# A change to a kernel

A Trainium2 kernel in Tile for eight cores. Each change is traced through the code before it is run; then its result is given, and at the end why.

## The reference

~~~python
import numpy as np
import jax
import jax.numpy as jnp
def _softmax(x, axis=-1):
    return jax.nn.softmax(x, axis=axis)
def _gelu(x):
    return jax.nn.gelu(x, approximate=True)
def _silu(x):
    return jax.nn.silu(x)
def _sigmoid(x):
    return jax.nn.sigmoid(x)
def _layernorm(x, axis=-1, eps=1e-05):
    m = jnp.mean(x, axis=axis, keepdims=True)
    v = jnp.var(x, axis=axis, keepdims=True)
    return (x - m) / jnp.sqrt(v + eps)
def _scatter_add(tgt, idx, src, axis=0):
    return tgt.at[idx].add(src)
def _segment_sum(src, seg, n):
    return jax.ops.segment_sum(src, seg, n)
kernel_name = 'mk_adaln_d1_jaxref_r8_2682d9'
def setup_float32(seed: int=0):
    np.random.seed(seed)
    _w = jnp.asarray
    def _L0_attn_setup():
        import jax, jax.numpy as jnp
        import numpy as np
        DIM_IN, DIM_K, DIM_V, NH = (128, 128, 128, 16)
        DK, DV = (DIM_K // NH, DIM_V // NH)
        key = jax.random.key(0)
        kx, kq, kk, kv = jax.random.split(key, 4)
        x = jax.random.normal(kx, (4, 256, DIM_IN), dtype=jnp.float32)
        Wq = jax.random.normal(kq, (DIM_K, DIM_IN), dtype=jnp.float32) / np.sqrt(DIM_IN)
        Wk = jax.random.normal(kk, (DK, DIM_IN), dtype=jnp.float32) / np.sqrt(DIM_IN)
        Wv = jax.random.normal(kv, (DV, DIM_IN), dtype=jnp.float32) / np.sqrt(DIM_IN)
        return {'x': x, 'Wq': Wq, 'Wk': Wk, 'Wv': Wv}
    _L0_attn_in = _L0_attn_setup()
    def _L0_ffn_setup():
        import jax, jax.numpy as jnp
        import numpy as np
        TOP_K = 2
        key = jax.random.key(0)
        ks = jax.random.split(key, 6)
        B, T, H, E, F = (2, 256, 128, 8, 512)
        s = 0.02
        return {'hidden_states': jax.random.normal(ks[0], (B, T, H), dtype=jnp.float32), 'router_w': jax.random.normal(ks[1], (E, H), dtype=jnp.float32) * s, 'w1': jax.random.normal(ks[2], (E, F, H), dtype=jnp.float32) * s, 'b1': jax.random.normal(ks[3], (E, F), dtype=jnp.float32) * s, 'w2': jax.random.normal(ks[4], (E, H, F), dtype=jnp.float32) * s, 'b2': jax.random.normal(ks[5], (E, H), dtype=jnp.float32) * s}
    _L0_ffn_in = _L0_ffn_setup()
    _L0_c = _w((lambda *s: np.random.randn(*s).astype(np.float32) * 0.05)(8, 128))
    _L0_wmod = _w((lambda *s: np.random.randn(*s).astype(np.float32) * 0.05)(128, 6 * 128) * 128 ** (-0.5))
    _d = {'L0_attn_x': _L0_attn_in['x'], 'L0_attn_Wq': _L0_attn_in['Wq'], 'L0_attn_Wk': _L0_attn_in['Wk'], 'L0_attn_Wv': _L0_attn_in['Wv'], 'L0_ffn_router_w': _L0_ffn_in['router_w'], 'L0_ffn_w1': _L0_ffn_in['w1'], 'L0_ffn_b1': _L0_ffn_in['b1'], 'L0_ffn_w2': _L0_ffn_in['w2'], 'L0_ffn_b2': _L0_ffn_in['b2'], 'L0_c': _L0_c, 'L0_wmod': _L0_wmod}
    _x0 = _d['L0_attn_x']
    _d['L0_attn_x'] = jax.random.normal(jax.random.fold_in(jax.random.key(0), 1), (8, 512, 128), dtype=_x0.dtype)
    del _x0
    return _d
def reference_float32(L0_attn_x, L0_attn_Wq, L0_attn_Wk, L0_attn_Wv, L0_ffn_router_w, L0_ffn_w1, L0_ffn_b1, L0_ffn_w2, L0_ffn_b2, L0_c, L0_wmod):
    def _L0_attn_ref(x, Wq, Wk, Wv):
        import jax, jax.numpy as jnp
        import numpy as np
        DIM_IN, DIM_K, DIM_V, NH = (128, 128, 128, 16)
        DK, DV = (DIM_K // NH, DIM_V // NH)
        B, S, _ = x.shape
        scale = 1.0 / np.sqrt(DK)
        q = (x @ Wq.T).reshape(B, S, NH, DK).transpose(0, 2, 1, 3)
        k = x @ Wk.T
        v = x @ Wv.T
        dist = jnp.einsum('bhqd,bkd->bhqk', q, k) * scale
        dist = jax.nn.softmax(dist, axis=-1)
        att = jnp.einsum('bhqk,bkd->bhqd', dist, v)
        return att.transpose(0, 2, 1, 3).reshape(B, S, DIM_V)
    def _L0_ffn_ref(hidden_states, router_w, w1, b1, w2, b2):
        import jax, jax.numpy as jnp
        import numpy as np
        TOP_K = 2
        x = hidden_states
        router_logits = jnp.einsum('bth,eh->bte', x, router_w)
        topk_values, topk_indices = jax.lax.top_k(router_logits, TOP_K)
        topk_weights = jax.nn.softmax(topk_values.astype(jnp.float32), axis=-1).astype(x.dtype)
        h1 = jnp.einsum('bth,efh->btef', x, w1) + b1
        h1 = jax.nn.gelu(h1, approximate=False)
        expert_outputs = jnp.einsum('btef,ehf->bteh', h1, w2) + b2
        gather_idx = topk_indices[..., None]
        topk_expert_outputs = jnp.take_along_axis(expert_outputs, gather_idx, axis=2)
        mixed_output = jnp.sum(topk_expert_outputs * topk_weights[..., None], axis=2)
        return mixed_output
    x = L0_attn_x
    mod = (_silu(L0_c) @ L0_wmod).reshape(L0_c.shape[0], 6, 1, -1)
    sa, ca, ga, sb, cb, gb = (mod[:, 0], mod[:, 1], mod[:, 2], mod[:, 3], mod[:, 4], mod[:, 5])
    ga = (2 * (ga >= 0) - 1) * jnp.maximum(jnp.abs(ga), 0.25)
    gb = (2 * (gb >= 0) - 1) * jnp.maximum(jnp.abs(gb), 0.25)
    h = _layernorm(x, axis=-1) * (1 + ca) + sa
    x = x + ga * _L0_attn_ref(h, L0_attn_Wq, L0_attn_Wk, L0_attn_Wv)
    h = _layernorm(x, axis=-1) * (1 + cb) + sb
    x = x + gb * _L0_ffn_ref(h, L0_ffn_router_w, L0_ffn_w1, L0_ffn_b1, L0_ffn_w2, L0_ffn_b2)
    return x
_drawn_inputs = setup_float32
def setup_float32(seed=0):
    import zlib
    import numpy as np
    out = dict(_drawn_inputs(seed))
    spreads = {}
    factors = {'L0_ffn_router_w': 6.366,
     'L0_ffn_w1': 6.052,
     'L0_ffn_b1': 8.0,
     'L0_ffn_w2': 5.951,
     'L0_ffn_b2': 8.0}
    for name, (base, spread) in spreads.items():
        noise = np.random.default_rng([zlib.crc32(name.encode()), seed]).standard_normal(out[name].shape)
        drawn = base * np.exp(spread * noise) if base else spread * noise
        out[name] = jnp.asarray(drawn.astype(out[name].dtype))
    for name, factor in factors.items():
        out[name] = (out[name] * factor).astype(out[name].dtype)
    return out
def setup_inputs():
    return {k: jnp.asarray(v).astype(jnp.bfloat16) for k, v in setup_float32(0).items()}
def reference(**inputs):
    out = reference_float32(**{k: v.astype(jnp.float32) for k, v in inputs.items()})
    return jax.tree.map(lambda v: v.astype(jnp.bfloat16), out)
~~~

## The kernel

This version passes the check below. Parts that the changes do not touch are left out, as marked.

~~~python
import dataclasses
import math
from contextlib import ExitStack, nullcontext
from concourse import mybir
import concourse.bass as bass
from concourse.masks import make_identity
from concourse.replica_groups import get_cc_xor_peer_info
AF = mybir.ActivationFunctionType
ALU = mybir.AluOpType
BF = mybir.dt.bfloat16
F32 = mybir.dt.float32
I32 = mybir.dt.int32
# ... lines 13 to 16 left out
def input_shard_spec():
    cores = ("core_a", "core_b", "hbm")
    return {"L0_attn_x": (cores, None, None), "L0_c": (cores, None)}
def kernel(tc, ins, outs):
    nc = tc.nc
    out = outs[0]
    with (
        tc.tile_pool(name="const", bufs=1) as cp,
        tc.tile_pool(name="work", bufs=1) as wp,
        tc.tile_pool(name="pp", bufs=6) as pp,
        tc.tile_pool(name="dp", bufs=1, space=bass.MemoryType.DRAM) as dp,
        tc.tile_pool(name="ps_av", bufs=1, space=bass.MemoryType.PSUM) as ps_av,
        tc.tile_pool(name="ps_mm", bufs=1, space=bass.MemoryType.PSUM) as ps_mm,
        tc.tile_pool(name="ps_sc", bufs=3, space=bass.MemoryType.PSUM) as ps_sc,
    ):
        def mm_tile():
            return ps_mm.tile([128, 512], F32, name="mm")
        def av_tile():
            return ps_av.tile([128, 512], F32, name="av")
# ... lines 36 to 56 stand in the diff
            nc.sync.dma_start(out=b2n[:], in_=ins["L0_ffn_b2"][:, :])
            w1t0 = cp.tile([128, 8, 512], BF, name="w1t0")
            w2t0 = cp.tile([128, 4, 8, 128], BF, name="w2t0")
            b1z = cp.tile([128, 8, 512], BF, name="b1z")
            ident = cp.tile([128, 128], BF, name="ident")
            make_identity(nc, ident[:])
            wqT = cp.tile([128, 152], BF, name="wqT")
            nc.gpsimd.memset(wqT[:, 128:152], 0.0)
            wkT = cp.tile([128, 128], BF, name="wkT")
            nc.gpsimd.memset(wkT[:], 0.0)
            vz = cp.tile([128, 4, 48], BF, name="vz")
            nc.gpsimd.memset(vz[:], 0.0)
            nc.gpsimd.memset(vz[:, :, 24:25], 1.0)
            epsc = cp.tile([128, 1], F32, name="epsc")
            nc.gpsimd.memset(epsc[:], EPS)
            identf = cp.tile([128, 128], F32, name="identf")
            nc.gpsimd.tensor_copy(identf[:], ident[:])
# ... lines 74 to 79 left out
            pidx = cp.tile([128, 1], I32, name="pidx")
# ... lines 81 to 98 left out
            w1r = ins["L0_ffn_w1"].rearrange("e f z -> (e f) z")
            w1o = w1t0[:].rearrange("p e f -> p (e f)").unsqueeze(1)
            for i in range(2):
                nc.sync.dma_start_transpose(out=w1o[:, :, 2048 * i:2048 * i + 2048], in_=w1r[2048 * i:2048 * i + 2048, :])
            nc.sync.dma_start(out=b1z[127:128, :, :], in_=ins["L0_ffn_b1"].rearrange("(o e) f -> o e f", o=1))
            w2r = ins["L0_ffn_w2"].rearrange("e h f -> (e h) f")
# ... lines 105 to 108 left out
            for a in range(2):
                base = wmod[:, 256 + 16 * a:256 + 16 * a + 128]
                nc.gpsimd.tensor_copy(
                    wg16[:, a, :].rearrange("p (g h d) -> p g h d", g=4, h=2),
                    dataclasses.replace(base, ap=[base.ap[0], [32, 4], [8, 2], [1, 16]]))
            mv = wp.tile([128, 4, 2], F32, name="mv1")
            rs1 = wp.tile([128, 4], F32, name="rs1")
            lnv = wp.tile([128, 4], F32, name="lnv")
            xn = wp.tile([128, 4, 128], BF, name="xn")
            hT = wp.tile([128, 512], BF, name="hT")
            kT = wp.tile([128, 512], BF, name="kT")
            qall = wp.tile([128, 4, 512], BF, name="qall")
            qT = [qall[:, j, :] for j in range(4)]
            def stats(t):
# ... lines 123 to 203 stand in the diff
                return [
                    lambda k=k, g=g: nc.tensor.matmul(
                        tl[g // 2][:, 512 * (g % 2) + 256 * k:512 * (g % 2) + 256 * k + 256],
                        lhsT=kT[32 * g:32 * g + 32, 128 * (2 * ktp + k):128 * (2 * ktp + k) + 128],
# ... lines 208 to 217 stand in the diff
            def av_mm(u, pav, ps):
                j, ktp = (u % 8) // 2, u % 2
                a, hh = divmod(j, 2)
                return [
                    lambda kt=kt, g=g: nc.tensor.matmul(
                        pav[32 * g:32 * g + 32, 256 * a:256 * a + 256],
                        lhsT=vz[:, kt, 16 - 16 * hh:48 - 16 * hh],
                        rhs=ps[g // 2][:, 512 * (g % 2) + 256 * (kt % 2):512 * (g % 2) + 256 * (kt % 2) + 256],
                        start=(hh == 0 and kt == 0), stop=(hh == 1 and kt == 3),
# ... lines 227 to 235 stand in the diff
                for i, t in enumerate((qT[0], kT[:])):
                    nc.gpsimd.tensor_tensor(sqs[i][:], t, t, op=ALU.mult)
            def t_norms(o):
                for t in range(4):
                    for i in range(2):
                        nc.tensor.matmul(o[:, 32 * t + 16 * i:32 * t + 16 * i + 16], lhsT=sqs[i][:, 128 * t:128 * t + 128], rhs=ones16[:, 16 * i:16 * i + 16], start=True, stop=True)
            def t_norms_max(o):
                v = o.rearrange("p (t i h) -> p i t h", t=4, i=2)
                for i in range(2):
                    nc.vector.tensor_reduce(nmx[:, i:i + 1], v[:, i, :, :], axis=mybir.AxisListType.XY, op=ALU.max)
            def t_flag():
                p = mm_tile()
                spin(p, 512)
# ... lines 249 to 252 left out
                nc.vector.tensor_reduce(top[:].unsqueeze(2), p[0:1, 0:256].rearrange("p (i t) -> p i t", i=2), axis=mybir.AxisListType.X, op=ALU.max)
                qk = wp.tile([1, 1], F32, name="qk")
                nc.vector.tensor_tensor(qk[:], top[:, 0:1], top[:, 1:2], op=ALU.mult)
                unsafe = wp.tile([1, 1], I32, name="unsafe")
# ... lines 257 to 259 left out
            def t_load(unsafe):
                engs = [mybir.EngineType.PE, mybir.EngineType.Activation, mybir.EngineType.DVE]
                flag = nc.values_load(unsafe[0:1, 0:1], engines=engs, min_val=0, max_val=1, skip_runtime_bounds_check_because="it is the result of a comparison")
# ... lines 263 to 268 left out
            tmod = cp.tile([128, 1], I32, name="tmod")
# ... lines 270 to 274 left out
            def guard(flag, pav):
                with tc.If(flag > 0):
                    m = mm_tile()
                    ptb = m[:].bitcast(BF)[:, 0:128]
                    pt = [pp.tile([128, 1024], BF, name="p") for _ in range(2)]
# ... lines 280 to 282 left out
                    qf_ = qall[:].rearrange("p j q -> p (j q)")
                    vwf = vw[:].rearrange("p k d -> p (k d)")
                    kzf = kz[:].rearrange("p g k -> p (g k)")
                    rows = [slice(32 * g, 32 * g + 32) for g in range(4)]
                    def half_(g):
                        return slice(512 * (g % 2), 512 * (g % 2) + 512)
                    with tc.tile_critical(sync_engine=mybir.EngineType.DVE):
                        te, ve, ae = nc.tensor, nc.vector, nc.scalar
                        with te.Fori(0, 16) as n:
# ... lines 292 to 295 left out
                            te.transpose(ptb, nm[:], ident[:]).then_inc(sT, 1)
# ... lines 297 to 300 left out
                        with te.Fori(0, 2) as a, te.Fori(0, 2) as hh, te.Fori(0, 2) as ktp:
                            done = a * 16 + hh * 8 + ktp * 4
                            for g in range(4):
                                te.wait_ge(sA, done + g)
                                score(g, ktp * 256, a * 1024 + hh * 512)
                            te.wait_ge(sA, done + 4)
                            for k in range(2):
                                for g in range(4):
                                    o = 512 * (g % 2) + 256 * k
                                    te.matmul(pav[:, bass.ds(a * 256, 256)], lhsT=vwf[:, bass.ds(ktp * 480 + (240 * k + 112 - 32 * g) - hh * 16, 128)], rhs=pt[g // 2][:, o:o + 256], start=False, stop=False, skip_group_check=True).then_inc(sT, 1)
# ... lines 311 to 314 left out
                        def spread():
                            for g in range(4):
                                ve.tensor_copy(kz[rows[g], g, :], kT[rows[g], :]).then_inc(sV, 1)
                        ve.memset(kz[:], 0.0).then_inc(sV, 1)
                        ve.memset(vw[:], 0.0).then_inc(sV, 1)
                        ve.memset(pav[:, 0:512], 0.0).then_inc(sV, 1)
                        ve.wait_ge(sV, 3)
                        spread()
                        ve.tensor_copy(vw[:, :, 112:121], vz[:, :, 16:25]).then_inc(sV, 1)
                        with ve.Fori(0, 16) as n:
# ... lines 325 to 328 left out
                            ve.tensor_scalar(nm[:].rearrange("p (g d) -> p g d", g=4)[:, :, 8:9], rm[:].unsqueeze(2), -1.0, None, op0=ALU.mult).then_inc(sV, 1)
                            ve.wait_ge(sT, n * 5 + 5)
                            q_ = qf_[:, bass.ds(n * 128, 128)]
                            ve.scalar_tensor_tensor(q_, q_, low[:], ptb, op0=ALU.mult, op1=ALU.add).then_inc(sV, 1)
                        ve.wait_ge(sV, 104)
                        ve.tensor_scalar(kT[:], kT[:], one8[:], None, op0=ALU.add).then_inc(sV, 1)
                        ve.wait_ge(sV, 105)
                        spread()
                        with ae.Fori(0, 8) as i:
                            for g in range(4):
                                ae.wait_ge(sT, i * 16 + (82 + 2 * g))
                                ae.activation(pt[g // 2][:, half_(g)], m[:], AF.Exp, scale=SCALE).then_inc(sA, 1)
                        for i in range(2):
                            for g in range(4):
                                ae.wait_ge(sT, 210 + 8 * i + 2 * g)
                                ae.activation(pexp[8 + i][g // 2][:, half_(g)], m[:], AF.Exp, scale=SCALE).then_inc(sA, 1)
            gate16 = cp.tile([128, 2], F32, name="gate16")
            gbc = cp.tile([128, 1], F32, name="gbc")
            cb1 = cp.tile([128, 1], F32, name="cb1")
            sb_ = cp.tile([128, 1], F32, name="sb_")
            qb = cp.tile([128, 128], BF, name="qb")
            qf = cp.tile([128, 128], F32, name="qf")
            dgb = cp.tile([128, 128], F32, name="dgb")
            gbB = cp.tile([128, 128], F32, name="gbB")
            rwT = cp.tile([128, 8], F32, name="rwT")
# ... lines 354 to 390 stand in the diff
                nc.vector.tensor_copy(md[:], p[:, 0:5])
                nc.vector.tensor_scalar(cb1[:], md[:, 4:5], 1.0, None, op0=ALU.add)
                g3 = md[:, 0:3]
                sgn = wp.tile([128, 3], F32, name="sgn")
                nc.vector.tensor_scalar(sgn[:], g3, 0.0, 2.0, op0=ALU.is_ge, op1=ALU.mult)
                ngm = wp.tile([128, 3], F32, name="ngm")
                nc.vector.tensor_scalar(ngm[:], g3, -1.0, 0.25, op0=ALU.mult, op1=ALU.max)
                mag = wp.tile([128, 3], F32, name="mag")
# ... lines 399 to 407 stand in the diff
                nc.vector.tensor_scalar(gate16[:], gm[:], 1.0, None, op0=ALU.add)
                nc.vector.tensor_copy(gbc[:], gt[:, 2:3])
                nc.vector.tensor_copy(sb_[:], md[:, 3:4])
                nc.vector.tensor_scalar(qf[:], econ[:], cb1[:], None, op0=ALU.mult)
                nc.vector.tensor_copy(qf[:, 127:128], sb_[:])
                nc.vector.tensor_copy(qb[:], qf[:])
                nc.vector.tensor_scalar(dgb[:], identf[:], gbc[:], None, op0=ALU.mult)
# ... lines 415 to 422 stand in the diff
                p = mm_tile()
                spin(p, 256)
                nc.tensor.matmul(p[:, 0:128], lhsT=onesf[:], rhs=dgb[:], start=True, stop=True)
                nc.tensor.matmul(p[:, 128:136], lhsT=qf[:], rhs=rwT[:], start=True, stop=True)
                t_norms(p[:, 256:384])
                nc.vector.tensor_copy(gbB[:], p[:, 0:128])
                nc.vector.tensor_copy(rwQ[:], p[:, 128:136])
                t_norms_max(p[:, 256:384])
                nc.vector.tensor_tensor(b2r[0:8, :], b2n[:], gbB[0:8, :], op=ALU.mult)
            def t_w2(e):
                nc.gpsimd.tensor_tensor(
                    w2T[:, e, :, :], w2t0[:, :, e, :],
                    gbB[:].unsqueeze(1).to_broadcast([128, 4, 128]), op=ALU.mult)
            def t_w1(e, p=None, c0=0, c1=512, o=0):
                if p is None:
                    p = mm_tile()[:]
                    spin(p, 512)
                nc.tensor.matmul(p[:, o:o + c1 - c0], lhsT=qb[:], rhs=w1t0[:, e, c0:c1], start=True, stop=True)
                return lambda: nc.vector.tensor_tensor(w1T[:, e, c0:c1], p[:, o:o + c1 - c0], b1z[:, e, c0:c1], op=ALU.add)
# ... lines 442 to 447 left out
            def post_evac(h, pav, a):
                nc.vector.tensor_scalar(accS[h][:, a, :], pav[:, 256 * a:256 * a + 256], gate16[:, a:a + 1], None, op0=ALU.mult)
            mid = {}
            def post1(h, pt):
                pb = pt.bitcast(BF)[:, 0:512]
                pv = pb.rearrange("p (t g a q) -> p t g a q", t=2, g=4, a=2)
                for t in range(2):
                    for a in range(2):
                        nc.tensor.transpose(pv[:, t, :, a, :], accS[h][:, a, 128 * t:128 * t + 128], ident[:])
# ... lines 457 to 459 left out
                nc.vector.reciprocal(rec[:].unsqueeze(2), ph[:, :, 8:9])
                yield
                at = wp.tile([128, 32, 8], F32, name=f"at{h}")
                nc.vector.tensor_tensor(at[:], ph[:, :, 0:8], rec[:].unsqueeze(2).to_broadcast([128, 32, 8]), op=ALU.mult)
                yield
                nc.vector.tensor_tensor(
                    x1[h][:].rearrange("p a b -> p (a b)"), at[:].rearrange("p a b -> p (a b)"),
                    xt[:, 2 * h:2 * h + 2, :].rearrange("p a b -> p (a b)"), op=ALU.add)
# ... lines 468 to 472 left out
                for t in range(2):
                    nc.vector.bn_aggr(mv2[:, t, :], sts[t][:])
                ve = wp.tile([128, 2], F32, name=f"ve{h}")
                nc.vector.tensor_scalar(ve[:], mv2[:, :, 1], EPS, None, op0=ALU.add)
# ... lines 477 to 479 left out
            def post1b(h):
                mv2, rs = mid[h]
                for t in range(2):
                    nc.vector.tensor_scalar(xn2f[h][:, t, 0:127], x1[h][:, t, 0:127], mv2[:, t, 0:1], rs[:, t:t + 1], op0=ALU.subtract, op1=ALU.mult)
            def post2(h, pt):
                for t in range(2):
                    nc.tensor.transpose(pt[:, 128 * t:128 * t + 128], xn2f[h][:, t, :], identf[:])
                yield
                nc.vector.tensor_copy(xTf[h][:], pt[:, 0:256])
                yield
                nc.vector.tensor_copy(xTb[h][:], pt[:, 0:256])
            def post3(h, pt):
                for t in range(2):
                    nc.tensor.matmul(pt[:, 8 * t:8 * t + 8], lhsT=xTf[h][:, 128 * t:128 * t + 128], rhs=rwQ[:], start=True, stop=True)
                yield
                lg = pt[:, 0:16].rearrange("p (a b) -> p a b", a=2)
# ... lines 496 to 501 left out
                nc.vector.tensor_tensor(df[:].unsqueeze(2), mx[:, :, 1:2], mx[:, :, 0:1], op=ALU.subtract)
# ... lines 503 to 507 left out
            def post3w(h):
# ... lines 509 to 511 left out
                ws = [wp.tile([128, 2, 8], F32, name=f"wk{h}_{k}") for k in range(2)]
                e1 = wp.tile([128, 2], F32, name=f"e1{h}")
                nc.vector.tensor_scalar(e1[:], tw[:], 1.0, None, op0=ALU.add)
                for k in range(2):
                    nc.vector.tensor_tensor(
                        eqs[k][:], iot[:].unsqueeze(1).to_broadcast([128, 2, 8]),
                        ixf[:, :, k:k + 1].to_broadcast([128, 2, 8]), op=ALU.is_equal)
                nc.vector.reciprocal(w01[:, :, 0], e1[:])
                yield
                nc.vector.tensor_tensor(w01[:, :, 1], w01[:, :, 0], tw[:], op=ALU.mult)
                for k in range(2):
                    nc.vector.tensor_tensor(ws[k][:], eqs[k][:], w01[:, :, k:k + 1].to_broadcast([128, 2, 8]), op=ALU.mult)
                    yield
                nc.vector.tensor_tensor(wts[h][:], ws[0][:], ws[1][:], op=ALU.add)
                yield
                nc.vector.tensor_copy(wb[h][:, :, 0:8], wts[h][:])
            def run(*gens):
                gens = list(gens)
                while gens:
                    for g in list(gens):
# ... lines 532 to 536 left out
            def post4(h, pt):
                ptb = pt.bitcast(BF)
                for t in range(2):
                    nc.tensor.transpose(ptb[:, 128 * t:128 * t + 128], wb[h][:, t, :], ident[:])
                yield
                nc.vector.tensor_copy(wbT[h][:], ptb[:, 0:256])
            def post5(h, pt):
                for t in range(2):
                    nc.tensor.matmul(pt[:, 128 * t:128 * t + 128], lhsT=wbT[h][:, 128 * t:128 * t + 128], rhs=b2r[:], start=True, stop=True)
                yield
                for t in range(2):
                    src = acc if (h, t) == (1, 0) else x1
                    nc.vector.tensor_tensor(acc[h][:, t, :], pt[:, 128 * t:128 * t + 128], src[h][:, t, :], op=ALU.add)
# ... lines 550 to 554 left out
            def moe_a(i):
                h, lo, hi, es = units[i]
                n = 128 * (hi - lo)
                blocks = [(e, ft) for e in es for ft in range(4)]
                ph = sc_tile()
                for k, (e, ft) in enumerate(blocks):
                    nc.tensor.matmul(ph[:, n * k:n * k + n], lhsT=w1T[:, e, 128 * ft:128 * ft + 128], rhs=xTb[h][:, 128 * lo:128 * hi], start=True, stop=True)
# ... lines 562 to 565 left out
                for k, (e, ft) in enumerate(blocks):
                    for t in range(lo, hi):
                        ges[(h, t, e, ft)] = g_[:, n * k + 128 * (t - lo):n * k + 128 * (t - lo) + 128]
            def o_tile():
                nb[0] += 1
                return (mm_tile if nb[0] % 2 else av_tile)()[:]
            filler = []
            odd = wp.tile([128, 128], F32, name="odd")
            def moe_b(i, also=None):
                h, lo, hi, es = units[i]
                jobs = [(e, t) for e in es for t in range(lo, hi)]
                if i > 12:
                    kinds = {13: (av_tile, sc_tile), 14: (sc_tile, mm_tile), 15: (av_tile, sc_tile)}[i]
# ... lines 579 to 582 left out
                def stt(k, e, t):
                    dst = outb[:, 2 * h + t, :] if e == 7 else acc[h][:, t, :]
                    src = x1 if e == 0 and (h, t) == (1, 0) else acc
                    if (h, t) == (1, 1) and e % 2:
                        if e == 1:
                            nc.vector.tensor_scalar(odd[:], po[k], wts[h][:, t, e:e + 1], None, op0=ALU.mult)
                        else:
                            nc.vector.scalar_tensor_tensor(odd[:], po[k], wts[h][:, t, e:e + 1], odd[:], op0=ALU.mult, op1=ALU.add)
                        if e == 7:
                            nc.vector.tensor_tensor(dst, acc[h][:, t, :], odd[:], op=ALU.add)
                        return
                    nc.vector.scalar_tensor_tensor(dst, po[k], wts[h][:, t, e:e + 1], src[h][:, t, :], op0=ALU.mult, op1=ALU.add)
                for k, (e, t) in enumerate(jobs):
                    for ft in range(4):
                        nc.tensor.matmul(po[k], lhsT=ges.pop((h, t, e, ft)), rhs=w2T[:, e, ft, :], start=(ft == 0), stop=(ft == 3))
# ... lines 598 to 608 left out
            pavs = {}
            def spun(n):
                p = mm_tile()
                for i in range(n):
                    spin(p, 512)
                return p[:]
            def do_w1(e):
                t_w1(e)()
            def with_w1(n, e, half, f):
                p = spun(n)
                ev = t_w1(e, p, 256 * half, 256 * half + 256, 256)
                f(p)
                ev()
            def post3_0():
                p = spun(1)
                ev = [t_w1(7, p, 0, 256, 256), t_w1(6, p, 256, 384, 128)]
                run(post3(0, p))
# ... lines 626 to 632 stand in the diff
                5: [lambda: open_cc(), lambda: flags.append(t_flag())],
                6: [lambda: flags.append(t_load(flags.pop())), lambda: do_w1(0)],
                7: [lambda: do_w1(1)],
                8: [lambda: guard(flags[0], pavs[0]), lambda: post_evac(0, pavs[0], 0), lambda: post_evac(0, pavs[0], 1), lambda: do_w1(2)],
                9: [lambda: with_w1(1, 3, 0, lambda p: run(post1(0, p))), lambda: post1b(0)],
                10: [lambda: do_w1(4)],
                11: [lambda: do_w1(5)],
                12: [lambda: with_w1(1, 3, 1, lambda p: run(post2(0, p)))],
                13: [lambda: post_evac(1, pavs[1], 0), post3_0],
            }
            for e in range(8):
                misc[5 + e].append(lambda e=e: t_w2(e))
            parts = [(0, 2), (2, 3), (3, 4)]
# ... lines 646 to 651 left out
            def open_cc():
                ccs.append(stack.enter_context(tc.collective(replica_groups=[list(range(8))], shared_outs=[e_[:] for e_ in ev], sems=3)))
            def deliver(i):
                cc = ccs[0]
                lo, hi = parts[i]
                for arm in tc.SwitchCoreId([mybir.EngineType.Pool], n=128):
# ... lines 658 to 664 left out
                            tot += bin(get_cc_xor_peer_info(base + s, s).peer_dma_mask).count("1")
                        cc.wait_inc(cc.sems[i], tot, acquire=[ev[i][:]])
                    else:
                        peer = get_cc_xor_peer_info(arm.logical, r)
                        cc.remote_dma(
                            ev[0][:, r, :] if i == 0 else ev[i][r, :, :], outb[:, lo:hi, :].rearrange("p a b -> p (a b)"),
                            remote_sem=cc.sems[i], pid=peer.peer_pid, routing_id=peer.peer_routing_id, dma_engine_mask=peer.peer_dma_mask)
                if i == 0:
                    o = out[:, 0:256, :].rearrange("r (p t) d -> p r (t d)", t=2)
                    nc.sync.dma_start(out=o[:, 0, :], in_=outb[:, 0:2, :].rearrange("p t d -> p (t d)"))
                    nc.sync.dma_start(out=o[:, 1:8, :], in_=ev[0][:, 1:8, :])
                else:
                    rows = slice(128 + 128 * i, 256 + 128 * i)
# ... lines 678 to 697 stand in the diff
                3: lambda p: post2(1, p),
                4: lambda p: post3(1, p),
                9: lambda p: post4(1, p),
                10: lambda p: post5(1, p),
            }
            with tc.manual_schedule(engines={mybir.EngineType.DVE}):
                nc.scalar.preload_act_table_set("gelu_and_others")
                av(14, pavs[1])
                moe_a(0)
                p = mm_tile()[:]
                evs = [t_w1(7, p, 256, 512, 256), t_w1(6, p, 384, 512, 128)]
                run(post3w(0))
                for f in evs:
                    f()
                moe_a(1)
                av(15, pavs[1])
                moe_a(2)
                p = o_tile()
                f4, f5, f1 = post4(0, p), post5(0, p[:, 256:512]), post1(1, av_tile()[:])
                next(f4)
                post_evac(1, pavs[1], 1)
# ... lines 719 to 736 left out
        with ExitStack() as stack, tc.manual_schedule(engines={mybir.EngineType.PE, mybir.EngineType.Activation, mybir.EngineType.Pool}):
            body(stack)
~~~

## The check

Each version is built for the chip and then run in the instruction-level simulator with its race detector on. The run must end, and the outputs must be finite and agree with the reference within bounds. A version can fail by a data race, a semaphore race, a deadlock, NaN or inf, wrong values, a read of memory that it has not written, or a refusal by the build. The simulator fills memory that was never written with NaN and refuses most reads of bytes that still belong to an earlier tile. Tile gives a tile its slot at its first write; tiles of one tag take their slots in the order in which the code first writes them, while other ready work may be reordered; a deadlock over slots is found when the kernel is built.

## Change 1, to the kernel above

~~~diff
--- before.py
+++ after.py
@@ -36,21 +36,21 @@
         def sc_tile():
             return ps_sc.tile([128, 1024], F32, name="sc")
         def body(stack):
+            c_col = cp.tile([128, 1], BF, name="c_col")
+            nc.scalar.dma_start(out=c_col[:], in_=ins["L0_c"][0:1, :].rearrange("o p -> p o"))
             nc.scalar.preload_act_table_set("natural_log_exp_and_others")
             xt = cp.tile([128, 4, 128], BF, name="xt")
             x_d = ins["L0_attn_x"][0]
             nc.sync.dma_start(out=xt[:, 0:2, :], in_=x_d[0:256, :].rearrange("(p t) d -> p t d", t=2))
-            c_col = cp.tile([128, 1], BF, name="c_col")
-            nc.sync.dma_start(out=c_col[:], in_=ins["L0_c"][0:1, :].rearrange("o p -> p o"))
             wmod = cp.tile([128, 768], BF, name="wmod")
             nc.sync.dma_start(out=wmod[:], in_=ins["L0_wmod"][:, :])
-            nc.sync.dma_start(out=xt[:, 2:4, :], in_=x_d[256:512, :].rearrange("(t p) d -> p t d", t=2))
+            wq = cp.tile([128, 128], BF, name="wq")
+            nc.sync.dma_start(out=wq[:], in_=ins["L0_attn_Wq"][:, :])
             wk = cp.tile([8, 128], BF, name="wk")
             nc.sync.dma_start(out=wk[:], in_=ins["L0_attn_Wk"][:, :])
-            wq = cp.tile([128, 128], BF, name="wq")
-            nc.sync.dma_start(out=wq[:], in_=ins["L0_attn_Wq"][:, :])
             wv = cp.tile([8, 128], BF, name="wv")
             nc.sync.dma_start(out=wv[:], in_=ins["L0_attn_Wv"][:, :])
+            nc.sync.dma_start(out=xt[:, 2:4, :], in_=x_d[256:512, :].rearrange("(t p) d -> p t d", t=2))
             rw = cp.tile([8, 128], BF, name="rw")
             nc.sync.dma_start(out=rw[:], in_=ins["L0_ffn_router_w"][:, :])
             b2n = cp.tile([8, 128], BF, name="b2n")
@@ -123,81 +123,84 @@
                 st = wp.tile([128, 6], F32, name=f"st1{t}")
                 nc.vector.bn_stats(st[:], xt[:, t, :])
                 return st
-            def rstd(a):
-                s = slice(2 * a, 2 * a + 2)
+            def rstd(lo, hi):
+                s = slice(lo, hi)
                 nc.scalar.activation(lnv[:, s], mv[:, s, 1], AF.Ln, bias=epsc[:])
                 nc.scalar.activation(rs1[:, s], lnv[:, s], AF.Exp, scale=-0.5)
             def norm(t):
                 nc.vector.tensor_scalar(xn[:, t, :], xt[:, t, :], mv[:, t, 0:1], rs1[:, t:t + 1], op0=ALU.subtract, op1=ALU.mult)
             def spin(o, n):
                 nc.tensor.matmul(o[:, 0:n], lhsT=warm[:, 0:128], rhs=warm[:, 0:n], start=True, stop=True)
-            def proj(o, w, half):
-                nc.tensor.matmul(o, lhsT=w, rhs=hT[:, 256 * half:256 * half + 256], start=True, stop=True)
+            def proj(o, w, lo, hi):
+                nc.tensor.matmul(o, lhsT=w, rhs=hT[:, lo:hi], start=True, stop=True)
             def wqv(j):
                 return wqT[:, 8 * j:8 * j + 128]
+            def xpose(p, t, k):
+                nc.tensor.transpose(p[:].bitcast(BF)[:, 128 * k:128 * k + 128], xn[:, t, :], ident[:])
+            def modul(p, lo, hi):
+                nc.vector.tensor_scalar(hT[:, lo:hi], p[:].bitcast(BF)[:, 0:hi - lo], ca1[:], sa[:], op0=ALU.mult, op1=ALU.add)
+            sa = cp.tile([128, 1], F32, name="sa")
+            ca1 = cp.tile([128, 1], F32, name="ca1")
+            wvT = cp.tile([128, 8], BF, name="wvT")
+            msk = wp.tile([128, 1], F32, name="msk")
+            pm8 = wp.tile([128, 1], I32, name="pm8")
             with tc.manual_schedule(engines={mybir.EngineType.DVE}):
                 warm = cp.tile([128, 512], BF, name="warm")
                 nc.vector.memset(warm[:], 0.0)
                 pj = sc_tile()
-                for i in range(14):
+                for i in range(13):
                     spin(pj[:], 256)
-                st = [stats(t) for t in range(2)]
+                st0 = stats(0)
                 nc_ = wp.tile([128, 1], F32, name="nc_")
                 nc.vector.tensor_scalar(nc_[:], c_col[:], -1.0, 80.0, op0=ALU.mult, op1=ALU.min)
-                for t in range(2):
-                    nc.vector.bn_aggr(mv[:, t, :], st[t][:])
+                nc.vector.bn_aggr(mv[:, 0, :], st0[:])
                 ec = wp.tile([128, 1], F32, name="ec")
                 nc.scalar.activation(ec[:], nc_[:], AF.Exp)
-                rstd(0)
+                rstd(0, 1)
+                st1_ = stats(1)
                 ec1 = wp.tile([128, 1], F32, name="ec1")
                 nc.vector.tensor_scalar(ec1[:], ec[:], 1.0, None, op0=ALU.add)
+                nc.vector.bn_aggr(mv[:, 1, :], st1_[:])
+                rstd(1, 2)
                 rc = wp.tile([128, 1], F32, name="rc")
                 nc.vector.reciprocal(rc[:], ec1[:])
                 sc = wp.tile([128, 1], BF, name="sc")
                 nc.vector.tensor_tensor(sc[:], rc[:], c_col[:], op=ALU.mult)
-                for t in range(2):
-                    norm(t)
+                norm(0)
                 pm, pw = mm_tile(), av_tile()
                 pwb = pw[:].bitcast(BF)
+                pt = [sc_tile(), sc_tile()]
                 for i in range(2):
                     nc.tensor.matmul(pm[:, i:i + 1], lhsT=wmod[:, 128 * i:128 * i + 128], rhs=sc[:], start=True, stop=True)
-                sa = cp.tile([128, 1], F32, name="sa")
-                ca1 = cp.tile([128, 1], F32, name="ca1")
+                nc.tensor.transpose(pwb[:, 0:128], wq[:], ident[:])
+                nc.tensor.transpose(pwb[:, 128:136], wk[:], ident[0:8, 0:8])
+                nc.tensor.transpose(pwb[:, 136:144], wv[:], ident[0:8, 0:8])
                 nc.vector.tensor_scalar(ca1[:], pm[:, 1:2], 1.0, None, op0=ALU.add)
                 nc.vector.tensor_copy(sa[:], pm[:, 0:1])
-                pt = [sc_tile(), sc_tile()]
-                def xpose(a):
-                    ptb = pt[a][:].bitcast(BF)
-                    for k in range(2):
-                        nc.tensor.transpose(ptb[:, 128 * k:128 * k + 128], xn[:, 2 * a + k, :], ident[:])
-                def modul(a):
-                    ptb = pt[a][:].bitcast(BF)
-                    nc.vector.tensor_scalar(hT[:, 256 * a:256 * a + 256], ptb[:, 0:256], ca1[:], sa[:], op0=ALU.mult, op1=ALU.add)
-                spin(pt[0][:], 256)
-                xpose(0)
-                nc.tensor.transpose(pwb[:, 128:136], wk[:], ident[0:8, 0:8])
-                nc.tensor.transpose(pwb[:, 0:128], wq[:], ident[:])
+                xpose(pt[0], 0, 0)
+                norm(1)
                 nc.scalar.copy(
                     wkT[:].rearrange("p (g d) -> p g d", g=4)[:, :, 0:8],
                     pwb[:, 128:136].unsqueeze(1).to_broadcast([128, 4, 8]),
                 )
                 nc.scalar.copy(wqT[:, 0:128], pwb[:, 0:128])
-                st = [stats(t) for t in (2, 3)]
-                modul(0)
-                for t in range(2):
-                    nc.vector.bn_aggr(mv[:, 2 + t, :], st[t][:])
-                rstd(1)
-                pk, pq = mm_tile(), av_tile()
-                for i in range(2):
-                    spin(pt[1][:], 256)
-                proj(pk[:, 0:256], wkT[:], 0)
-                proj(pq[:, 0:256], wqv(0), 0)
-                for i in range(4):
-                    spin(pt[1][:], 256)
-                nc.vector.tensor_copy(kT[:, 0:256], pk[:, 0:256])
-                nc.scalar.copy(qT[0][:, 0:256], pq[:, 0:256])
-                for t in range(2):
-                    norm(2 + t)
+                xpose(pt[1], 1, 0)
+                modul(pt[0], 0, 128)
+                pq, pk = mm_tile(), av_tile()
+                def kq(t):
+                    lo = 128 * t
+                    proj(pk[:, lo:lo + 128], wkT[:], lo, lo + 128)
+                    for j in range(4):
+                        proj(pq[:, 128 * j:128 * j + 128], wqv(j), lo, lo + 128)
+                def kq_copy(t):
+                    lo = 128 * t
+                    nc.vector.tensor_copy(kT[:, lo:lo + 128], pk[:, lo:lo + 128])
+                    q_ = pq[:].rearrange("p (j q) -> p j q", j=4)
+                    nc.scalar.copy(qall[:, 0:2, lo:lo + 128], q_[:, 0:2, :])
+                    nc.vector.tensor_copy(qall[:, 2:4, lo:lo + 128], q_[:, 2:4, :])
+                kq(0)
+                modul(pt[1], 128, 256)
+                kq_copy(0)
             pexp = {}
             def scores_mm(u, tl):
                 half, j, ktp = u // 8, (u % 8) // 2, u % 2
@@ -208,10 +211,22 @@
                         rhs=qT[j][32 * g:32 * g + 32, 256 * half:256 * half + 256],
                         start=True, stop=True)
                     for k in range(2) for g in range(4)]
+            def mini_scores(u, tl):
+                for j in range(4):
+                    for g in range(4):
+                        c = 512 * (g % 2) + 128 * j
+                        nc.tensor.matmul(
+                            tl[g // 2][:, c:c + 128],
+                            lhsT=kT[32 * g:32 * g + 32, 128 * u[1]:128 * u[1] + 128],
+                            rhs=qT[j][32 * g:32 * g + 32, 128 * u[0]:128 * u[0] + 128],
+                            start=True, stop=True)
             def scores(u):
                 tl = [sc_tile(), sc_tile()]
-                for f in scores_mm(u, tl):
-                    f()
+                if type(u) is tuple:
+                    mini_scores(u, tl)
+                else:
+                    for f in scores_mm(u, tl):
+                        f()
                 pexp[u] = [pp.tile([128, 1024], BF, name="p") for _ in range(2)]
                 for gp in range(2):
                     nc.scalar.activation(pexp[u][gp][:], tl[gp][:], AF.Exp, scale=SCALE)
@@ -227,9 +242,24 @@
                         skip_group_check=True,
                         tile_position=(0, 32 * g))
                     for kt in (2 * ktp, 2 * ktp + 1) for g in range(4)]
+            def mini_av(u, pav, ps):
+                for j in range(4):
+                    a, hh = divmod(j, 2)
+                    for g in range(4):
+                        c = 512 * (g % 2) + 128 * j
+                        nc.tensor.matmul(
+                            pav[32 * g:32 * g + 32, 256 * a + 128 * u[0]:256 * a + 128 * u[0] + 128],
+                            lhsT=vz[:, u[1], 16 - 16 * hh:48 - 16 * hh],
+                            rhs=ps[g // 2][:, c:c + 128],
+                            start=(hh == 0 and u[1] == 0), stop=False,
+                            skip_group_check=True,
+                            tile_position=(0, 32 * g))
             def av(u, pav):
-                for f in av_mm(u, pav, pexp.pop(u)):
-                    f()
+                if type(u) is tuple:
+                    mini_av(u, pav, pexp.pop(u))
+                else:
+                    for f in av_mm(u, pav, pexp.pop(u)):
+                        f()
             sqs = [wp.tile([128, 512], BF, name=f"sq{i}") for i in range(2)]
             nmx = wp.tile([128, 2], F32, name="nmx")
             def t_square():
@@ -354,37 +384,38 @@
             rwQ = cp.tile([128, 8], F32, name="rwQ")
             w1T = cp.tile([128, 8, 512], BF, name="w1T")
             w2T = cp.tile([128, 8, 4, 128], BF, name="w2T")
-            def t_k1q1():
+            def t_v01():
+                for kt in range(2):
+                    nc.tensor.matmul(pk[:, 256 + 8 * kt:264 + 8 * kt], lhsT=hT[:, 128 * kt:128 * kt + 128], rhs=wvT[:], start=True, stop=True)
+                nc.vector.tensor_copy(vz[:, 0:2, 16:24], pk[:, 256:272].rearrange("p (k d) -> p k d", k=2))
+            def t_x23():
+                st = [stats(t) for t in (2, 3)]
+                for t in range(2):
+                    nc.vector.bn_aggr(mv[:, 2 + t, :], st[t][:])
+                rstd(2, 4)
+                for t in range(2):
+                    norm(2 + t)
                 p = mm_tile()
-                proj(p[:, 0:256], wkT[:], 1)
-                pw2 = av_tile()
-                nc.tensor.transpose(pw2[:].bitcast(BF)[:, 0:8], wv[:], ident[0:8, 0:8])
-                proj(pw2[:, 256:512], wqv(1), 0)
-                nc.vector.tensor_copy(kT[:, 256:512], p[:, 0:256])
-                nc.vector.tensor_copy(wvT[:], pw2[:].bitcast(BF)[:, 0:8])
-                nc.vector.tensor_copy(qT[1][:, 0:256], pw2[:, 256:512])
-            wvT = cp.tile([128, 8], BF, name="wvT")
-            def t_vq2():
+                for i in range(2):
+                    spin(p, 512)
+                for k in range(2):
+                    xpose(p, 2 + k, k)
+                modul(p, 256, 512)
+            def t_k23mod():
                 p = mm_tile()
-                spin(p, 256)
-                spin(p, 256)
-                for kt in range(4):
-                    nc.tensor.matmul(p[:, 8 * kt:8 * kt + 8], lhsT=hT[:, 128 * kt:128 * kt + 128], rhs=wvT[:], start=True, stop=True)
-                proj(p[:, 256:512], wqv(2), 0)
-                nc.vector.tensor_copy(vz[:, :, 16:24], p[:, 0:32].rearrange("p (k d) -> p k d", k=4))
-                nc.vector.tensor_copy(qT[2][:, 0:256], p[:, 256:512])
-            def t_q3mod():
-                p = mm_tile()
-                spin(p, 512)
-                spin(p, 256)
-                proj(p[:, 0:256], wqv(3), 0)
+                for i in range(3):
+                    spin(p, 512)
+                proj(p[:, 0:256], wkT[:], 256, 512)
+                for kt in (2, 3):
+                    nc.tensor.matmul(p[:, 464 + 8 * kt:472 + 8 * kt], lhsT=hT[:, 128 * kt:128 * kt + 128], rhs=wvT[:], start=True, stop=True)
                 pb = p[:].bitcast(BF)
                 nc.tensor.transpose(pb[:, 512:520], rw[:], ident[0:8, 0:8])
                 for a in range(2):
                     nc.tensor.matmul(p[:, 384 + a:385 + a], lhsT=wg16[:, a, :], rhs=sc[:], start=True, stop=True)
                 for o, i in ((2, 5), (3, 3), (4, 4)):
                     nc.tensor.matmul(p[:, 384 + o:385 + o], lhsT=wmod[:, 128 * i:128 * i + 128], rhs=sc[:], start=True, stop=True)
-                nc.vector.tensor_copy(qT[3][:, 0:256], p[:, 0:256])
+                nc.vector.tensor_copy(kT[:, 256:512], p[:, 0:256])
+                nc.vector.tensor_copy(vz[:, 2:4, 16:24], p[:, 480:496].rearrange("p (k d) -> p k d", k=2))
                 nc.vector.tensor_copy(rwT[:], pb[:, 512:520])
                 p = p[:, 384:389]
                 md = wp.tile([128, 5], F32, name="md")
@@ -399,9 +430,7 @@
                 nc.vector.tensor_tensor(mag[:], g3, ngm[:], op=ALU.max)
                 gt = wp.tile([128, 3], F32, name="gt")
                 nc.vector.scalar_tensor_tensor(gt[:], sgn[:], -1.0, mag[:], op0=ALU.add, op1=ALU.mult)
-                pm8 = wp.tile([128, 1], I32, name="pm8")
                 nc.vector.tensor_scalar(pm8[:], pidx[:], 8, None, op0=ALU.bitwise_and)
-                msk = wp.tile([128, 1], F32, name="msk")
                 nc.vector.tensor_scalar(msk[:], pm8[:], 0, None, op0=ALU.is_equal)
                 gm = wp.tile([128, 2], F32, name="gm")
                 nc.vector.tensor_scalar(gm[:], gt[:, 0:2], 1.0, msk[:], op0=ALU.subtract, op1=ALU.mult)
@@ -415,8 +444,8 @@
             def t_q4(j):
                 p = mm_tile()
                 spin(p, 512)
-                proj(p[:, 0:256], wqv(j), 1)
-                proj(p[:, 256:512], wqv(j + 1), 1)
+                proj(p[:, 0:256], wqv(j), 256, 512)
+                proj(p[:, 256:512], wqv(j + 1), 256, 512)
                 nc.vector.tensor_copy(qT[j][:, 256:512], p[:, 0:256])
                 nc.vector.tensor_copy(qT[j + 1][:, 256:512], p[:, 256:512])
             def t_gbrw():
@@ -626,7 +655,8 @@
                 for f in ev:
                     f()
             misc = {
-                1: [t_q3mod],
+                0: [t_x23],
+                1: [t_k23mod],
                 2: [lambda: t_q4(0), t_square],
                 3: [lambda: t_q4(2)],
                 4: [t_gbrw, t_masks],
@@ -678,20 +708,22 @@
                     nc.sync.dma_start(out=out[0, rows, :], in_=outb[:, lo, :])
                     nc.sync.dma_start(out=out[1:8, rows, :], in_=ev[i][1:8, :, :])
             flags = []
-            scores(0)
-            xpose(1)
-            modul(1)
-            t_k1q1()
+            seq = [(0, 0), (1, 0), (0, 1), (1, 1), 1, 3, 5, 7] + list(range(8, 16))
+            scores(seq[0])
+            with tc.manual_schedule(engines={mybir.EngineType.DVE}):
+                nc.vector.tensor_copy(wvT[:], pwb[:, 136:144])
+                pq = mm_tile()
+                kq(1)
+                kq_copy(1)
+                t_v01()
             for u in range(15):
                 with tc.manual_schedule(engines={mybir.EngineType.DVE}) if 5 <= u <= 8 or u >= 12 else nullcontext():
-                    scores(u + 1)
-                    if u == 0:
-                        t_vq2()
-                    else:
+                    scores(seq[u + 1])
+                    if u:
                         h = (u - 1) // 8
                         if h not in pavs:
                             pavs[h] = av_tile()[:]
-                        av(u - 1, pavs[h])
+                        av(seq[u - 1], pavs[h])
                     for f in misc.get(u, []):
                         f()
             extra = {
~~~

### Trace

1. The diff, hunk by hunk.
 - Loads: `c_col` moves to the scalar queue; `wq`, `wk`, `wv` move ahead of the second half of `xt`. No semaphores.
 - Prologue: `rstd(lo, hi)`, `proj(o, w, lo, hi)`, `xpose(p, t, k)`, `modul(p, lo, hi)` work per 128 tokens. `sa`, `ca1`, `wvT`, `msk`, `pm8` are declared earlier. The transpose of `wv` goes to `pwb[:, 136:144]`. `kq`/`kq_copy` use `pq` (tag mm) and `pk` (tag av).
 - Scores: `mini_scores(u, tl)` handles tuple units (query tile, key tile).
 - AV: `mini_av` writes `pav` columns `256*a + 128*u[0]`, with `start=(hh == 0 and u[1] == 0)`.
 - Tasks: `t_v01`, `t_x23`, `t_k23mod` replace `t_k1q1`, `t_vq2`, `t_q3mod`; `t_q4` gets token bounds.
 - `misc` gains key 0; `seq` gives the unit order; `wvT` is copied after `scores(seq[0])`.

2. Loads. `c_col` is written before `nc_` reads it, and `wq`/`wk`/`wv` before their transposes. Each tile keeps its name and shape, and the tracked reads order the DMAs. A plain load from the scalar queue is HWDGE, which is legal. `xt[:, 2:4, :]` lands later, but only `t_x23` and later post work read it. This closes.

3. Prologue data. `rstd(0, 1)` reads `mv[:, 0:1, 1]` after `bn_aggr` of tile 0, and `rstd(1, 2)` follows `bn_aggr` of tile 1. `norm(0)` and `norm(1)` read `rs1` columns 0 and 1. `modul(pt[0], 0, 128)` reads bf16 columns 0:128, which `xpose(pt[0], 0, 0)` wrote; `modul(pt[1], 128, 256)` matches its own transpose. The transposes into `pwb` end at bf16 column 144, each run even and 4-byte aligned. `wqv(j)` reaches column 152 at j=3, inside `wqT`, whose tail was zeroed. The ScalarE copies read PSUM and write SBUF, which is legal.

4. First projections. `kq(0)` writes `pk[:, 0:128]` and four 128-column blocks of `pq`; each start clears bits, but none of these blocks accumulates. `kq(1)` uses `pk[:, 128:256]` and a new `pq`. `t_v01` uses `pk[:, 256:272]`. One bank holds 512 columns, so all fit. `kq_copy` fills all four j of `qall` for its 128 tokens.

5. Slots of tag av (bufs=1). `pw` is the first tile, `pk` the next. `nc.vector.tensor_copy(wvT[:], pwb[:, 136:144])` still reads `pw` after `kq(0)` has written `pk` in code order. Can `pk` get its slot? It must wait for that copy. The copy depends on the transpose of `wv`, which precedes `kq(0)` on PE. If DVE runs it only after `kq_copy(0)`, there is a cycle: `kq_copy(0)` waits on `kq(0)`, which waits on the slot. The two stand in different DVE `manual_schedule` blocks, and other ready work may be reordered. Whether order is kept across two such blocks is shown by no printed line. A build deadlock is therefore possible but not established.

6. Tag sc (bufs=3, two banks each): `pj`, `pt[0]` and `pt[1]` take the three slots. `scores((0, 0))` needs two; `pj` is finished after its spins and `pt[0]` after its `modul`, so two are available. Tag mm: `pm` is read into `ca1` and `sa` before `pq`'s first write; the second `pq` follows `kq_copy(0)`. `pavs[0]` follows `t_v01`, the last reader of `pk`. These close.

7. Coverage. Tuple units give (query tile 0, 1) × (key tile 0, 1) over all four j. Units 1, 3, 5, 7 have ktp=1, so key tiles 2 and 3, j=0..3. Together they cover half 0 exactly once. Each needs its keys: (0, 1) is scored at u=1, after `kq_copy(1)`; unit 1 at u=3, after `t_k23mod` wrote `kT[:, 256:512]` at u=1. Unit 8 is scored at u=7, after both `t_q4` calls. `vz[:, 0:2]` is written by `t_v01` before the first AV, and `vz[:, 2:4]` at u=1 before unit 1's AV at u=5.

8. Guard. At u=8, `scores(seq[9])` has made `pexp[9]`, `pexp[8]` exists, and `av(seq[7], ...)` has run. The indices `pexp[8 + i]` agree with `seq`. This closes.

9. Written bits in `pav`. All of `pav` is one bank, and g selects one quadrant by `pav[32 * g:32 * g + 32, ...]`. The Trainium skill's PSUM page says a starting matmul clears bits over the whole bank in the quadrants it writes, and that a later non-starting matmul overwrites where a bit is clear. Do the groups overlap in time? Per quadrant:
 - (0, 0): j=0 starts columns 0:128; j=1 adds there. j=2 starts columns 256:384 and clears the bits of 0:128; j=3 adds to 256:384.
 - (1, 0): j=0 starts 128:256 and clears 256:384. j=1 adds. j=2 starts 384:512 and clears 128:256. j=3 adds to 384:512.
 - (0, 1): no start. j=0 writes 0:128, whose bits are clear, so it overwrites key tile 0's sum; j=1 adds. j=2 overwrites 256:384; j=3 adds.
 - (1, 1): j=0 overwrites 128:256; j=1 adds. j=2 and j=3 add to 384:512, whose bits are still set.

10. Does the former order escape this? There a=0 ran all its units 0..3 before unit 4 started a=1, so the cleared bits belonged to a finished group. Here unfinished groups are cleared. The later units 1, 3, 5, 7 have `kt` 2 and 3, never start, and only add to what is left. Nothing printed restores key tile 0.

11. Size of the error. Numerator and the ones column at `vz[:, :, 24:25]` are lost together, so `reciprocal` stays finite: three quarters of the outputs of half 0 are a softmax over 384 keys instead of 512. The gates have magnitude at least 0.25, so attention shifts `x1` by about one percent. The router takes the top two of eight experts from it, so some tokens change expert and move by tenths. `guard` would redo the sums from zero, but only under `flag > 0`, the unsafe-range branch.

12. Other tasks. `t_x23` transposes into one mm tile at bf16 0:256 and `modul(p, 256, 512)` reads those. In `t_k23mod`, columns 464+8·kt are 480:488 and 488:496, matching the read `p[:, 480:496]`; the transpose at bf16 512:520 is fp32 256:260, disjoint from 384:389. Every group there is a single matmul, so clearing does no harm. On the chip `stop=False` changes nothing, since `last_mm` has no effect there.

13. Weighing. The cleared bits lose partial sums on every schedule that runs; the late `pwb` read could stop the build earlier, but only under an ordering rule across blocks that no line shows. The forecast is finite, wrong values from the second start in `mini_av`, with a slot deadlock as the alternative.

Verdict before the run: it gives wrong values (chance of passing: 5 in 100).

### Result

The version gave wrong values.

~~~text
AssertionError: relative error 2.345532e-02 > 2e-2
assert 0.02345532427088442 < 0.02
~~~

## Trying a fix

Step 9 found it. The relative error 2.345532e-02, just over 2e-2, fits the key-tile sums lost when `start=(hh == 0 and u[1] == 0)` fires with `pav` groups of one bank and quadrant unfinished. Zeroing `pav` and starting nothing there mends every unit order of half 0.

~~~diff
--- before.py
+++ after.py
@@ -252,5 +252,5 @@
                             lhsT=vz[:, u[1], 16 - 16 * hh:48 - 16 * hh],
                             rhs=ps[g // 2][:, c:c + 128],
-                            start=(hh == 0 and u[1] == 0), stop=False,
+                            start=False, stop=False,
                             skip_group_check=True,
                             tile_position=(0, 32 * g))
@@ -724,4 +724,6 @@
                         if h not in pavs:
                             pavs[h] = av_tile()[:]
+                            if h == 0:
+                                nc.vector.memset(pavs[h], 0.0)
                         av(seq[u - 1], pavs[h])
                     for f in misc.get(u, []):
~~~

With zeros in all 512 columns, a set bit adds onto zero and a clear bit overwrites, so each first product is right and no later start erases a partial sum. `guard` already uses the same pairing. Units 1, 3, 5 and 7 never start, and half 1 keeps its ordered starts. The memset becomes the tile's first write and waits for the reads of `pk`, which stand earlier. Some risk remains in that slot wait or in a second numerical fault. Chance of passing: 87 in 100.

The patched version passed the check.

The run confirms that the patched version meets the bounds; it was not run on a chip. The patch cures the fault. It adds a wait of the first AV matmul for the memset; that matmul already waited for DVE, which writes `vz[:, 0:2, 16:24]` and reads `pk`, the tile before `pav` in the one slot of tag av. The two hunks were tested only together. "mends every unit order of half 0" holds for the units in `seq`; units 0 and 4 would still start in `av_mm`. No other printed place needs mending.

## Why change 1 failed

The deciding rule is on the Trainium skill's PSUM page: a starting matmul clears the written bits, not the data, of the whole 2 KiB bank in the quadrants it writes, and a later non-starting matmul overwrites where the bit is clear.

The original kernel had the same condition in `av_mm`, but its unit order finished a=0 before a=1 started. The page measures this loss on trn2, without an error, so a chip would be harmed.

The trace in hindsight. The forecast was right. Steps 9 and 10 decided it: they follow the cleared bits column by column and compare the older unit order, and both hold on a recount. The pass of the patched version bears them out.

Step 11's "about one percent" and the expert flips were a guess; the runs give only the final ratio. Its remark on `guard` rested partly on left-out lines.

Step 5 left open a build deadlock over the late `pwb` read. The result settles that: the version was built and ran to the comparison, and the patched version, which keeps that read where it was, passed.

To carry over. When a change interleaves accumulation groups that share a PSUM bank and quadrant, list every starting matmul in issue order and check that no group whose bits it clears still has sums to add.
